# A change to a kernel

A Trainium2 kernel in raw Bass. Each change is traced through the code before it is run; then its result is given, and at the end why.

## The inputs

From the reference program:

~~~python
kernel_name = 'mk_audio_tower_d1_tok_audfeat512_r4_ec619f'
~~~

The reference program's inputs, by name, type and shape:

~~~text
x: float32 [32, 125, 64]
L0_tok_kernel: float32 [9, 64, 128]
L0_tok_bias: float32 [128]
L0_attn_Wk: float32 [128, 128]
L0_attn_bk: float32 [128]
L0_attn_Wv: float32 [128, 128]
L0_attn_bv: float32 [128]
L0_attn_Wq: float32 [128, 128]
L0_attn_bq: float32 [128]
L0_attn_Wo: float32 [128, 128]
L0_attn_bo: float32 [128]
L0_ffn_gate_w: float32 [8, 128]
L0_ffn_base_w1: float32 [8, 256, 128]
L0_ffn_spline_w1: float32 [8, 256, 128, 8]
L0_ffn_scaler_w1: float32 [8, 256, 128]
L0_ffn_base_w2: float32 [8, 256, 128]
L0_ffn_spline_w2: float32 [8, 256, 128, 8]
L0_ffn_scaler_w2: float32 [8, 256, 128]
L0_ffn_base_w3: float32 [8, 128, 256]
L0_ffn_spline_w3: float32 [8, 128, 256, 8]
L0_ffn_scaler_w3: float32 [8, 128, 256]
~~~

## The kernel

This version passes the check below. Parts that the changes do not touch are left out, as marked.

~~~python
from contextlib import ExitStack
import numpy as np
import concourse.bass as bass
from concourse import mybir
from concourse.alu_op_type import AluOpType as ALU
ACT = mybir.ActivationFunctionType
AX = mybir.AxisListType
F32 = mybir.dt.float32
I32 = mybir.dt.int32
U32 = mybir.dt.uint32
B, L, C = 32, 125, 64
K, D = 9, 128
S = L - K + 1
TOK = B * S
NE, TOPK, FF = 8, 2, 256
NB = 8
KC = NB + 1
NBLK = 6
BLK = KC * D
RAW = BLK + D
GB = 4
NG = B // GB
GT = GB * S
TAPS2 = (K + 1) // 2
TS = 128
NT = (TOK * TOPK + NE * (TS - 1)) // TS
REG = TOK + TS
RW = D + 2
WPG = NE * NBLK // NG
EPS_LN = 1e-5
# ... lines 31 to 37 stand in the diff
                  ("dump", 1), ("token", B), ("tile", NT + 1), ("half", GB), ("minushalf", GB),
                  ("b_tok", D), ("b_v", D), ("b_o", D), ("region", NE)):
    _cols[_name] = (_at, _at + _n)
    _at += _n
NCONST = _at
def constants():
# ... lines 44 to 46 left out
    put("ident", np.eye(D))
    s, t = np.arange(S)[:, None], np.arange(S)[None, :]
    put("decay", np.where(t > s, 0.1 * 0.9 ** np.maximum(t - 1 - s, 0), 0.0))
    put("before", (s < t).astype(np.float32))
    put("ones", np.ones((D, D)))
    put("expert", np.tile(np.arange(NE), (D, 1)))
    put("padrow", np.arange(NE)[None, :] * REG + np.arange(D)[:, None])
    put("dump", TOK + np.arange(D)[:, None])
    put("token", np.arange(B)[None, :] * S + np.arange(D)[:, None])
    put("tile", np.tile(np.arange(NT + 1), (D, 1)))
    put("half", np.full((D, GB), 0.5))
    put("minushalf", np.full((D, GB), -0.5))
    put("region", np.tile(np.arange(NE) * REG, (D, 1)))
    return c
def audio_tower(nc, x2, wconv, wattn, battn, wgate, wraw, consts, out):
    with ExitStack() as ctx:
        groups_memory = ExitStack()
        held_by = [ctx]
        def sb(name, shape, dt=F32):
            return held_by[0].enter_context(nc.sbuf_tensor(name, shape, dt))
        def ps(name, shape):
            return ctx.enter_context(nc.psum_tensor(name, shape, F32))
        def sem(name):
            return ctx.enter_context(nc.semaphore(name))
        w_scaled = nc.dram_tensor("w_scaled", (NE * NBLK, D, BLK), F32).ap()
        routed = nc.dram_tensor("routed", (NE * REG + TS, RW), F32).ap()
        cst = sb("cst", [D, NCONST])
        def const(name, rows=D):
            return cst[0:rows, _cols[name][0]:_cols[name][1]]
# ... lines 76 to 80 left out
        padrow = sb("padrow", [D, RW])
        padf = sb("padf", [D, NE])
        padi = sb("padi", [D, NE], I32)
        cnt_i = sb("cnt_i", [D, NE], I32)
        nt_i = sb("nt_i", [D, NE], I32)
# ... lines 86 to 88 left out
        first = sb("first", [D, NE])
        base = sb("base", [D, NE + 1])
        past = sb("past", [1, NT + 1, NE])
        past_n = sb("past_n", [1, NT + 1])
        is_e = sb("is_e", [1, NT + 1, NE + 1])
        rs_e = sb("rs_e", [1, NT + 1, NE + 1])
        rs_f = sb("rs_f", [1, NT + 1])
        eidx = sb("eidx", [1, NT + 1])
        expert9 = sb("expert9", [1, NE + 1])
        tile_row = sb("tile_row", [1, NT + 1], I32)
        tile_blk = sb("tile_blk", [1, NT + 1], I32)
        tile_new = sb("tile_new", [1, NT + 1], I32)
# ... lines 101 to 129 left out
        rows = [sb(f"rows{p}", [S, GB, TOPK, RW]) for p in range(2)]
# ... lines 131 to 134 left out
        topf = [sb(f"topf{p}", [S, GB, TOPK]) for p in range(2)]
# ... lines 136 to 138 left out
        oh = [[sb(f"oh{k}{p}", [S, GB, NE]) for p in range(2)] for k in range(TOPK)]
# ... lines 140 to 142 left out
        placek = [[sb(f"placek{k}{p}", [S, GB, NE]) for p in range(2)] for k in range(TOPK)]
        posf = [sb(f"posf{p}", [S, GB, TOPK]) for p in range(2)]
        pos = [sb(f"pos{p}", [S, GB * TOPK], I32) for p in range(2)]
        start_at = [sb(f"start_at{p}", [D, NE]) for p in range(2)]
        wst = [sb(f"wst{i}", [D, RAW]) for i in range(3)]
# ... lines 148 to 165 stand in the diff
            return b[0:S, 0:GB * n].rearrange("p (b n) -> p b n", b=GB)
        conv_ps = [tokens(bank[p], D) for p in range(2)]
        xnT_ps = bank[2][:, 0:GT]
# ... lines 169 to 178 left out
        hid_ps = [[bank[2 * p + i][:, 0:2 * TS].rearrange("p (k n) -> p k n", k=2) for i in range(2)]
                  for p in range(2)]
        y_ps = [bank[4 + p][:, 0:D] for p in range(2)]
        xT_ps = [bank[6 + p][:, 0:TS] for p in range(2)]
        n_ld = sem("params_loaded")
        s = {n: sem(n) for n in (
# ... lines 185 to 189 left out
            "x2_ready", "x2_copied", "ids_ready", "x2T_done", "x2T_ready", "logits_done", "lg_ready",
            "top_ready", "topi_ready", "topf_ready", "dlg_ready", "e2_ready", "e21_ready", "gate1_ready",
            "gate2_ready", "oh1_ready", "oh2_ready", "chosen_ready", "cum_ready", "places_done",
# ... lines 193 to 216 stand in the diff
            return 8 * each * (n - p + 2)
        NPARAM = 5
        def held(eng):
            eng.wait_ge(n_ld, 16 * NPARAM)
        def sp_group(sp, g, p):
# ... lines 222 to 225 left out
            sp.dma_start(xs[p][:], x2[:, bass.ds(g * GB * L, GB * L)]).then_inc(x_loaded[p], 16)
        def sp_weights(sp, g):
            for i in range(WPG):
                n = g * WPG + i
                sp.wait_ge(s["w_scaled_up"], n + 1)
                sp.dma_start(w_scaled[bass.ds(n, 1)].rearrange("o p c -> (o p) c"),
                             wst[i % 3][:, 0:BLK]).then_inc(w_stored[i % 3], 16)
                if isinstance(g, int) and not 3 <= n + 2 < NE * NBLK:
                    continue
                q = (i - 1) % 3
                if due(16 * (g * (WPG // 3) + (i + 2) // 3)):
                    sp.wait_ge(w_stored[q], 16 * (g * (WPG // 3) + (i + 2) // 3))
                sp.dma_start(wst[q][:], wraw[bass.ds(n + 2, 1)].rearrange("o p c -> (o p) c")
                             ).then_inc(w_loaded[q], 16)
        def sp_h2(sp, g, p):
            sp.wait_ge(s["h2_ready"], g + 1)
            sp.dma_start(out[bass.ds(g * GT, GT)].rearrange("(b t) d -> t b d", b=GB), h2[p][:]
                         ).then_inc(h2_stored[p], 16)
        def dve_weights(dve, g):
            for i in range(WPG):
                n = g * WPG + i
# ... lines 247 to 253 stand in the diff
            if due(g):
                pe.wait_ge(s["wsq_ready"], g)
            for b in range(GB):
                pe.matmul(wsq_ps[:, b:b + 1], xq4[p][:, b * L:b * L + S], const("ones")[:, 0:1],
                          start=True, stop=False)
                mm = pe.matmul(wsq_ps[:, b:b + 1], xq[p][0:C, b * L + K - 1:b * L + K - 1 + S],
                               const("ones")[0:C, 0:1], start=False, stop=True)
            mm.then_inc(s["window_sums"], 1)
        def pe_conv(pe, g, p, b):
            if b == 0:
                pe.wait_ge(x_loaded[p], nth(g, p))
                if due(g - 1):
                    pe.wait_ge(s["tanh_done"], g - 1)
            for j in range(TAPS2):
                n = D if j < TAPS2 - 1 else C
                mm = pe.matmul(conv_ps[p][:, b, :], xs[p][0:n, b * L + 2 * j:b * L + 2 * j + S],
                               wc[0:n, j * D:(j + 1) * D], start=(j == 0), stop=(j == TAPS2 - 1))
            if b == GB - 1:
                mm.then_inc(s["conv_done"], 1)
        def pe_xnT(pe, g, p):
# ... lines 274 to 276 left out
            for b in range(GB):
                mm = pe.transpose(xnT_ps[:, b * S:(b + 1) * S], xn[p][:, b, :], const("ident", S)[:, 0:S])
            mm.then_inc(s["xnT_done"], 1)
        def pe_qkv(pe, g, p):
# ... lines 281 to 289 left out
            for b in range(GB):
                mm = pe.matmul(v_ps[:, b, :], xnT[p][:, b * S:(b + 1) * S], wa[:, D:2 * D],
                               start=True, stop=True)
            mm.then_inc(s["qkv_done"], 1)
        def pe_scores(pe, g, p):
            pe.wait_ge(s["qT_ready"], g + 1)
            pe.wait_ge(s["kT_ready"], g + 1)
            for b in range(GB):
                mm = pe.matmul(at_ps[:, b, :], kT[p][:, b * S:(b + 1) * S], qT[p][:, b * S:(b + 1) * S],
                               start=True, stop=True)
            mm.then_inc(s["scores_done"], 1)
        def pe_mem(pe, g, p):
            pe.wait_ge(s["am_ready"], g + 1)
            pe.wait_ge(s["v_ready"], g + 1)
            for b in range(GB):
                mm = pe.matmul(memT_ps[:, b * S:(b + 1) * S], v[p][:, b, :], am[p][:, b, :],
                               start=True, stop=True)
            mm.then_inc(s["mem_done"], 1)
        def pe_o(pe, g, p):
            pe.wait_ge(s["memT_ready"], g + 1)
            for b in range(GB):
                mm = pe.matmul(o_ps[:, b, :], memT[p][:, b * S:(b + 1) * S], wa[:, 3 * D:4 * D],
                               start=True, stop=True)
            mm.then_inc(s["o_done"], 1)
        def pe_x2T(pe, g, p):
# ... lines 315 to 319 left out
            for b in range(GB):
                mm = pe.transpose(x2T_ps[:, b * S:(b + 1) * S], rows[p][:, b, 0, 0:D],
                                  const("ident", S)[:, 0:S])
            mm.then_inc(s["x2T_done"], 1)
        def pe_logits(pe, g, p):
            pe.wait_ge(s["x2T_ready"], g + 1)
            for b in range(GB):
                mm = pe.matmul(lg_ps[:, b, :], x2T[p][:, b * S:(b + 1) * S], wg[:], start=True, stop=True)
            mm.then_inc(s["logits_done"], 1)
# ... lines 329 to 333 left out
        def act_square(act, g, p):
            act.wait_ge(x_loaded[p], nth(g, p))
# ... lines 336 to 339 left out
            nc.scalar.activation(xq[p][:], xs[p][:], ACT.Square).then_inc(s["x_squared"], 1)
        def act_tanh(act, g, p):
# ... lines 342 to 345 left out
            for b in range(GB):
                a = nc.scalar.activation(y[p][:, b, :], conv_ps[p][:, b, :], ACT.Tanh,
                                         scale=wscale[p][:, b:b + 1])
            a.then_inc(s["tanh_done"], 1)
        def act_xnT(act, g, p):
# ... lines 351 to 353 left out
            nc.scalar.activation(xnT[p][:], xnT_ps, ACT.Copy).then_inc(s["xnT_ready"], 1)
        def act_qk(act, g, p):
# ... lines 356 to 358 left out
            nc.scalar.activation(qT[p][:], qT_ps, ACT.Identity, bias=ba[:, 1:2]).then_inc(s["qT_ready"], 1)
            nc.scalar.activation(kT[p][:], kT_ps, ACT.Identity, bias=ba[:, 0:1]).then_inc(s["kT_ready"], 1)
        def act_memT(act, g, p):
# ... lines 362 to 364 left out
            nc.scalar.activation(memT[p][:], memT_ps, ACT.Copy).then_inc(s["memT_ready"], 1)
        def act_x2(act, g, p):
            act.wait_ge(s["x2_ready"], g + 1)
            if due(nth(g - 2, p, GB * TOPK)):
                act.wait_ge(rows_sent[p], nth(g - 2, p, GB * TOPK))
            nc.scalar.activation(rows[p][:, :, 1, 0:D], rows[p][:, :, 0, 0:D], ACT.Copy
                                 ).then_inc(s["x2_copied"], 1)
        def act_x2T(act, g, p):
# ... lines 373 to 375 left out
            nc.scalar.activation(x2T[p][:], x2T_ps, ACT.Copy).then_inc(s["x2T_ready"], 1)
# ... lines 377 to 381 left out
        def pool_sq(pool, g, p):
            w2, w4 = GB * L - 2, GB * L - 6
# ... lines 384 to 393 left out
        def pool_wnorm(pool, g, p):
# ... lines 395 to 397 left out
            pool.tensor_tensor(wnorm[p][:], wsq[p][:], const("half", S), ALU.pow).then_inc(s["wnorm_ready"], 1)
        def pool_bias(pool, g, p):
            pool.wait_ge(s["tanh_done"], g + 1)
            yb = const("b_tok", S).unsqueeze(1).broadcast_to([S, GB, D])
            pool.tensor_tensor(y[p][:], y[p][:], yb, ALU.add).then_inc(s["y_biased"], 1)
# ... lines 403 to 408 left out
        def pool_hb(pool, g, p):
# ... lines 410 to 413 left out
            pool.tensor_tensor(hb[p][:], h[p][:], ob, ALU.add).then_inc(s["hb_ready"], 1)
# ... lines 415 to 420 left out
        def pool_rows(pool, g, p):
# ... lines 422 to 428 left out
            for b in range(GB):
                for k in range(TOPK):
                    i = b * TOPK + k
                    pool.indirect_dma_start(routed, bass.IndirectOffsetOnAxis(pos[p][:, i:i + 1], 0),
                                            rows[p][:, b, k, :], None).then_inc(rows_sent[p], 16)
# ... lines 434 to 449 left out
        def dve_ln(dve, g, p, src, st, mv, ve, stats, aggr, var):
# ... lines 451 to 459 left out
            nc.vector.tensor_scalar(ve[p][:], mv[p][:, :, 1], EPS_LN, None, ALU.add).then_inc(s[var], 1)
# ... lines 461 to 477 left out
        def dve_v(dve, g, p):
# ... lines 479 to 481 left out
            nc.vector.tensor_tensor(v[p][:], v_ps, const("b_v", S).unsqueeze(1).broadcast_to([S, GB, D]),
                                    ALU.add).then_inc(s["v_ready"], 1)
        def dve_am(dve, g, p):
# ... lines 485 to 487 left out
            nc.vector.tensor_tensor(am[p][:], at_ps, const("decay", S).unsqueeze(1).broadcast_to([S, GB, S]),
                                    ALU.mult).then_inc(s["am_ready"], 1)
        def dve_h2(dve, g, p):
            dve.wait_ge(s["o_done"], g + 1)
            dve.wait_ge(s["hb_ready"], g + 1)
            if due(nth(g - 2, p)):
                dve.wait_ge(h2_stored[p], nth(g - 2, p))
            nc.vector.tensor_tensor(h2[p][:], o_ps, hb[p][:], ALU.add).then_inc(s["h2_ready"], 1)
# ... lines 496 to 499 left out
        def dve_x2(dve, g, p):
            dve.wait_ge(s["rstd2_ready"], g + 1)
            if due(nth(g - 2, p, GB * TOPK)):
                dve.wait_ge(rows_sent[p], nth(g - 2, p, GB * TOPK))
# ... lines 504 to 514 left out
        def dve_top(dve, g, p):
# ... lines 516 to 531 left out
            nc.vector.tensor_copy(topf[p][:], topi[p][:, :, 0:TOPK]).then_inc(s["topf_ready"], 1)
# ... lines 533 to 553 left out
        def dve_gates(dve, g, p):
            dve.wait_ge(s["e2_ready"], g + 1)
            nc.vector.tensor_scalar(e21[p][:], e2[p][:], 1.0, None, ALU.add).then_inc(s["e21_ready"], 1)
# ... lines 557 to 561 left out
        def dve_places(dve, g, p):
# ... lines 563 to 567 left out
            nc.vector.tensor_tensor(count[q][:], place_ps[:, GB, :], count[p][:], ALU.add
                                    ).then_inc(s["count_ready"], 1)
            dve.wait_ge(s["place_ready"], g + 1)
            for k in range(TOPK):
                i = nc.vector.tensor_tensor(placek[k][p][:], place[p][:], oh[k][p][:], ALU.mult)
            i.then_inc(s["placek_ready"], 1)
            dve.wait_ge(s["count_ready"], g + 1)
            nc.vector.tensor_tensor(start_at[q][:], count[q][:], const("region"), ALU.add
                                    ).then_inc(s["start_ready"], 1)
            dve.wait_ge(s["placek_ready"], g + 1)
            for k in range(TOPK):
                i = nc.vector.tensor_reduce(posf[p][:, :, k], placek[k][p][:], AX.X, ALU.add)
            i.then_inc(s["posf_ready"], 1)
            dve.wait_ge(s["posf_ready"], g + 1)
            if due(nth(g - 2, p, GB * TOPK)):
                dve.wait_ge(rows_sent[p], nth(g - 2, p, GB * TOPK))
            nc.vector.tensor_copy(pos[p][:].rearrange("p (b k) -> p b k", b=GB), posf[p][:]
                                  ).then_inc(s["pos_ready"], 1)
        def steps(engine_step, eng):
            n = NG
# ... lines 588 to 591 left out
            with eng.Fori(2, n // 2) as j:
# ... lines 593 to 598 left out
        def _(sp):
# ... lines 600 to 604 left out
            def step(par, g1, g2_, g3):
                if g1 is not None:
                    sp_group(sp, g1, par)
                    if isinstance(g1, int) and g1 == 0:
# ... lines 609 to 615 left out
            for i in range(3):
                sp.wait_ge(w_stored[i], 16 * NE * NBLK // 3)
            sp.wait_ge(s["tables_ready"], 1)
            for p in range(2):
                sp.wait_ge(rows_sent[p], nth(NG - 2 + p, p, GB * TOPK))
            sp.wait_ge(s["pad_sent"], 16 * (NE + 1))
# ... lines 622 to 631 stand in the diff
                if new is None:
                    sp.dma_start(dst, src).then_inc(blk_loaded[k], 16)
                else:
                    sp.dma_start(dst, src, cond=(new > 0)).then_inc(blk_loaded[k], 16)
            def tile_info(t):
# ... lines 637 to 660 stand in the diff
                sp.wait_ge(h2_stored[p], nth(NG - 2 + p, p))
        @block.tensor
        def _(pe):
# ... lines 664 to 687 left out
                if g3 is not None:
                    pe_places(pe, g3, par)
            steps(step, pe)
# ... lines 691 to 735 stand in the diff
            def step(par, g1, g2_, g3):
                if g1 is not None:
                    act_square(act, g1, par)
# ... lines 739 to 749 left out
                if g2_ is not None:
                    act_memT(act, g2_, 1 - par)
            steps(step, act)
# ... lines 753 to 814 stand in the diff
            pool.wait_ge(n_ld, 16 * NPARAM)
            def step(par, g1, g2_, g3):
                if g1 is not None:
# ... lines 818 to 828 left out
            pool.wait_ge(s["table"], NG * (GB - 1) + 2)
            for e in range(NE):
                pool.indirect_dma_start(routed, bass.IndirectOffsetOnAxis(padi[:, e:e + 1], 0),
                                        padrow[:], None).then_inc(s["pad_sent"], 16)
            pool.dma_start(routed[NE * REG:NE * REG + TS], padrow[:]).then_inc(s["pad_sent"], 16)
            pool.dma_start(out[TOK:TOK + TS], padrow[:, 0:D]).then_inc(s["dump_zeroed"], 16)
            pool.wait_ge(s["dump_zeroed"], 16)
            for p in range(2):
# ... lines 837 to 868 stand in the diff
        @block.vector
        def _(dve):
            dve.wait_ge(n_ld, 16 * NPARAM)
# ... lines 872 to 874 left out
            nc.vector.tensor_copy(start_at[0][:], const("region")).then_inc(s["setup"], 1)
            nc.vector.memset(padrow[:, 0:D + 1], 0.0).then_inc(s["setup"], 1)
            nc.vector.tensor_copy(padrow[:].bitcast(I32)[:, D + 1:D + 2], const("dump")).then_inc(s["setup"], 1)
            nc.vector.memset(expert9[:, NE:NE + 1], float(NE)).then_inc(s["setup"], 1)
            nc.vector.tensor_copy(expert9[:, 0:NE], const("expert", 1)).then_inc(s["setup"], 1)
# ... lines 880 to 906 left out
            done = [NG * (GB - 1)]
# ... lines 908 to 912 left out
            link(nc.vector.tensor_tensor(padf[:], const("padrow"), tot[:], ALU.add))
            link(nc.vector.tensor_copy(padi[:], padf[:]))
            link(nc.vector.tensor_scalar(cnt_i[:], tot[:], float(TS - 1), None, ALU.add))
            link(nc.vector.tensor_scalar(nt_i[:], cnt_i[:], TS.bit_length() - 1, None, ALU.logical_shift_right))
# ... lines 917 to 919 left out
            for d in (1, 2, 4):
                link(nc.vector.tensor_copy(b[:, 0:d], a[:, 0:d]))
                link(nc.vector.tensor_tensor(b[:, d:NE], a[:, d:NE], a[:, 0:NE - d], ALU.add))
                a, b = b, a
            end = a
            link(nc.vector.tensor_tensor(first[:], end[:], nt_f[:], ALU.subtract))
            link(nc.vector.scalar_tensor_tensor(base[:, 0:NE], first[:], -float(TS), const("region"),
                                                ALU.mult, ALU.add))
            tiles = const("tile", 1)
            n1 = NT + 1
            link(nc.vector.tensor_tensor(past[:], tiles.unsqueeze(2).broadcast_to([1, n1, NE]),
                                         end[0:1].unsqueeze(1).broadcast_to([1, n1, NE]), ALU.is_ge))
            link(nc.vector.tensor_reduce(past_n[:], past[:], AX.X, ALU.add))
            link(nc.vector.tensor_tensor(is_e[:], expert9[:].unsqueeze(1).broadcast_to([1, n1, NE + 1]),
                                         past_n[:].unsqueeze(2).broadcast_to([1, n1, NE + 1]), ALU.is_equal))
            link(nc.vector.tensor_tensor(rs_e[:], is_e[:], base[0:1].unsqueeze(1).broadcast_to([1, n1, NE + 1]),
                                         ALU.mult))
            link(nc.vector.scalar_tensor_tensor(rs_e[:, :, NE], tiles, -float(TS), is_e[:, :, NE],
                                                ALU.mult, ALU.mult))
            link(nc.vector.scalar_tensor_tensor(rs_e[:, :, NE], is_e[:, :, NE], float(NE * REG),
                                                rs_e[:, :, NE], ALU.mult, ALU.add))
            link(nc.vector.tensor_reduce(rs_f[:], rs_e[:], AX.X, ALU.add))
            link(nc.vector.scalar_tensor_tensor(rs_f[:], tiles, float(TS), rs_f[:], ALU.mult, ALU.add))
            link(nc.vector.tensor_copy(tile_row[:], rs_f[:]))
            link(nc.vector.tensor_scalar(eidx[:], past_n[:], float(NE - 1), float(NBLK), ALU.min, ALU.mult))
            link(nc.vector.tensor_copy(tile_blk[:], eidx[:]))
# ... lines 946 to 999 stand in the diff
           L0_ffn_scaler_w3):
    import concourse.bacc as bacc
# ... lines 1002 to 1013 left out
    for name, bias in (("b_tok", L0_tok_bias), ("b_v", L0_attn_bv), ("b_o", L0_attn_bo)):
        consts[:, _cols[name][0]:_cols[name][1]] = np.asarray(bias)[None, :]
# ... lines 1016 to 1022 stand in the diff
        blocks(*(np.asarray(w) for w in (L0_ffn_spline_w1, L0_ffn_spline_w2, L0_ffn_spline_w3)), NB),
        blocks(*(np.asarray(w) for w in (L0_ffn_base_w1, L0_ffn_base_w2, L0_ffn_base_w3)), 1),
# ... lines 1025 to 1032 left out
    out = nc.dram_tensor("out_0", (TOK + TS, D), F32, kind="ExternalOutput").ap()
# ... lines 1034 to 1036 left out
~~~

## The check

Each version is built for the chip and then run in the instruction-level simulator with its race detector on. The run must end, and the outputs must be finite and agree with the reference within bounds. A version can fail by a data race, a semaphore race, a deadlock, NaN or inf, wrong values, a read of memory that it has not written, or a refusal by the build. The simulator fills memory that was never written with NaN and refuses most reads of bytes that still belong to an earlier tile.

## Change 1, to the kernel above

~~~diff
--- before.py
+++ after.py
@@ -31,7 +31,8 @@
 EPS_TOK = 1e-7
 LAM_HALF = 1.0 / (1.0 + EPS_TOK)
 H_GRID = 2.0 / 5
-assert NT % 2 == 0 and NG % 2 == 0 and WPG % 3 == 0
+ROOT3 = 3.0 ** 0.5
+assert NT % 2 == 0 and NG % 2 == 0 and WPG == NBLK
 _cols = {}
 _at = 0
 for _name, _n in (("ident", D), ("decay", S), ("before", S), ("ones", D), ("expert", NE), ("padrow", NE),
@@ -148,18 +149,23 @@
         groups_memory.close()
         held_by[0] = ctx
         wb = [sb(f"wb{k}", [D, KC, D]) for k in range(NBLK)]
-        xr = [sb(f"xr{p}", [TS, RW]) for p in range(2)]
-        gate = [sb(f"gate{p}", [TS, 1]) for p in range(2)]
-        number = [sb(f"number{p}", [TS, 1], I32) for p in range(2)]
-        u = [[sb(f"u{c}{p}", [D, TS]) for p in range(2)] for c in range(3)]
-        th = [sb(f"th{c}", [D, TS]) for c in range(3)]
-        feat = [[sb(f"feat{c}{p}", [D, KC, TS]) for p in range(2)] for c in range(3)]
-        fa = [sb(f"fa{c}", [D, NB, TS]) for c in range(3)]
-        fm2 = [sb(f"fm2{c}", [D, NB, TS]) for c in range(3)]
-        fr1 = [sb(f"fr1{c}", [D, NB, TS]) for c in range(3)]
-        fs2 = [sb(f"fs2{c}", [D, NB, TS]) for c in range(3)]
-        fs1 = [sb(f"fs1{c}", [D, NB, TS]) for c in range(3)]
-        g2 = [sb(f"g2{i}", [D, TS]) for i in range(2)]
+        xr = [sb(f"xr{p}", [TS, D]) for p in range(2)]
+        tag = [sb(f"tag{p}", [TS, 2]) for p in range(2)]
+        u_in = [sb(f"u_in{p}", [D, TS]) for p in range(2)]
+        th_in = sb("th_in", [D, TS])
+        feat_in = [sb(f"feat_in{p}", [D, KC, TS]) for p in range(2)]
+        dist_in = sb("dist_in", [D, NB, TS])
+        z_in = sb("z_in", [D, NB, TS])
+        a2_in = sb("a2_in", [D, NB, TS])
+        z2_in = sb("z2_in", [D, NB, TS])
+        u_mid = sb("u_mid", [D, 2, TS])
+        th_mid = sb("th_mid", [D, 2, TS])
+        feat_mid = [sb(f"feat_mid{p}", [D, KC, 2, TS]) for p in range(2)]
+        dist_mid = sb("dist_mid", [D, NB, 2, TS])
+        m_mid = sb("m_mid", [D, NB, 2, TS])
+        a2_mid = sb("a2_mid", [D, NB, 2, TS])
+        z2_mid = sb("z2_mid", [D, NB, 2, TS])
+        g2 = sb("g2", [D, 2, TS])
         ye = [sb(f"ye{p}", [TS, D]) for p in range(2)]
         bank = [ps(f"bank{i}", [D, 512]) for i in range(8)]
         def tokens(b, n):
@@ -193,24 +199,18 @@
             "place_ready", "placek_ready", "posf_ready", "pos_ready", "count_ready", "start_ready",
             "w_scaled_up", "setup", "table", "tables_ready",
             "pad_sent", "dump_zeroed",
-            "tags_ready", "xT_done", "hidden_done", "g2_ready", "expert_out", "ye_ready", "out_added", "pool_goes_on")}
+            "xT_done", "hidden_done", "g2_ready", "u_in_ready", "dist_in_ready", "z_in_ready", "th_in_ready",
+            "a2_in_ready", "z2_in_ready", "x_in_ready", "y_in_ready", "silu_in_ready", "feat_in_ready",
+            "u_mid_ready", "dist_mid_ready", "m_mid_ready", "th_mid_ready", "a2_mid_ready", "z2_mid_ready",
+            "x_mid_ready", "y_mid_ready", "silu_mid_ready", "feat_mid_ready", "half_used", "ye_ready", "out_added", "pool_goes_on")}
         x_loaded = [sem(f"x_loaded{p}") for p in range(2)]
         h2_stored = [sem(f"h2_stored{p}") for p in range(2)]
         rows_sent = [sem(f"rows_sent{p}") for p in range(2)]
         row_loaded = [sem(f"row_loaded{p}") for p in range(2)]
+        tag_loaded = [sem(f"tag_loaded{p}") for p in range(2)]
         w_loaded = [sem(f"w_loaded{i}") for i in range(3)]
         w_stored = [sem(f"w_stored{i}") for i in range(3)]
         blk_loaded = [sem(f"blk_loaded{k}") for k in range(NBLK)]
-        u_ready = [sem(f"u_ready{c}") for c in range(3)]
-        abs_ready = [sem(f"abs_ready{c}") for c in range(3)]
-        m2_ready = [sem(f"m2_ready{c}") for c in range(3)]
-        r1_ready = [sem(f"r1_ready{c}") for c in range(3)]
-        s1_ready = [sem(f"s1_ready{c}") for c in range(3)]
-        s2_ready = [sem(f"s2_ready{c}") for c in range(3)]
-        th_ready = [sem(f"th_ready{c}") for c in range(3)]
-        c1_ready = [sem(f"c1_ready{c}") for c in range(3)]
-        c2_ready = [sem(f"c2_ready{c}") for c in range(3)]
-        feat_ready = [sem(f"feat_ready{c}") for c in range(3)]
         def due(n):
             return not isinstance(n, int) or n > 0
         def nth(n, p, each=1):
@@ -247,7 +247,7 @@
                 dve.wait_ge(w_loaded[i % 3], 16 * (g * (WPG // 3) + i // 3 + 1))
                 w3 = wst[i % 3][:, 0:NB * D].rearrange("p (c o) -> p c o", c=NB)
                 scaler = wst[i % 3][:, BLK:RAW].unsqueeze(1).broadcast_to([D, NB, D])
-                nc.vector.scalar_tensor_tensor(w3, w3, -1.0 / 6.0, scaler, ALU.mult, ALU.mult
+                nc.vector.scalar_tensor_tensor(w3, w3, 1.0 / 6.0 if i < 4 else -1.0 / 6.0, scaler, ALU.mult, ALU.mult
                                                ).then_inc(s["w_scaled_up"], 1)
         def pe_window(pe, g, p):
             pe.wait_ge(s["sq_quads"], g + 1)
@@ -622,10 +622,8 @@
             def load_rows(t, p):
                 if due(t - 1):
                     sp.wait_ge(s["xT_done"], t - 1)
-                if due(t - 1):
-                    sp.wait_ge(s["tags_ready"], t - 1)
                 r = sp.value_load(tile_row[0:1, bass.ds(t, 1)], min_val=0, max_val=NE * REG)
-                sp.dma_start(xr[p][:], routed[bass.ds(r, TS)]).then_inc(row_loaded[p], 16)
+                sp.dma_start(xr[p][:], routed[bass.ds(r, TS), 0:D]).then_inc(row_loaded[p], 16)
             def load_block(k, blk, new):
                 src = w_scaled[bass.ds(blk + k, 1)].rearrange("o p c -> (o p) c")
                 dst = wb[k][:].rearrange("p c o -> p (c o)")
@@ -637,24 +635,38 @@
                 return (sp.value_load(tile_blk[0:1, bass.ds(t, 1)], min_val=0, max_val=(NE - 1) * NBLK),
                         sp.value_load(tile_new[0:1, bass.ds(t, 1)], min_val=0, max_val=1))
             load_rows(0, 0)
+            load_rows(1, 1)
             blk0 = sp.value_load(tile_blk[0:1, 0:1], min_val=0, max_val=(NE - 1) * NBLK)
             for k in range(NBLK):
                 load_block(k, blk0, None)
-            load_rows(1, 1)
-            def tile(t, p, more=True):
-                if more:
-                    load_rows(t + 2, p)
-                blk, new = tile_info(t + 1)
+            def first_blocks(t):
+                blk, new = tile_info(t)
                 for k in range(4):
-                    sp.wait_ge(s["hidden_done"], 4 * t + k + 1)
+                    sp.wait_ge(s["hidden_done"], 4 * (t - 1) + k + 1)
                     load_block(k, blk, new)
+            def last_blocks(t):
+                blk, new = tile_info(t)
                 for k in range(4, NBLK):
-                    sp.wait_ge(s["expert_out"], t + 1)
+                    sp.wait_ge(s["half_used"], 2 * (t - 1) + k - 3)
                     load_block(k, blk, new)
-            with sp.Fori(0, NT // 2 - 1) as j:
-                tile(j * 2, 0)
-                tile(j * 2 + 1, 1)
-            tile(NT - 2, 0, more=False)
+            load_rows(2, 0)
+            first_blocks(1)
+            load_rows(3, 1)
+            first_blocks(2)
+            load_rows(4, 0)
+            first_blocks(3)
+            load_rows(5, 1)
+            with sp.Fori(2, NT // 2 - 1) as j:
+                for p in range(2):
+                    last_blocks(j * 2 + p - 3)
+                    first_blocks(j * 2 + p)
+                    load_rows(j * 2 + p + 2, p)
+            last_blocks(NT - 5)
+            first_blocks(NT - 2)
+            last_blocks(NT - 4)
+            first_blocks(NT - 1)
+            for t in range(NT - 3, NT):
+                last_blocks(t)
             for k in range(NBLK):
                 sp.wait_ge(blk_loaded[k], 16 * NT)
             for p in range(2):
@@ -691,45 +703,47 @@
             def turn_x(t, p):
                 pe.wait_ge(row_loaded[p], nth(t, p))
                 if due(t - 1):
-                    pe.wait_ge(u_ready[0], t - 1)
-                pe.transpose(xT_ps[p], xr[p][:, 0:D], const("ident")).then_inc(s["xT_done"], 1)
+                    pe.wait_ge(s["u_in_ready"], t - 1)
+                pe.transpose(xT_ps[p], xr[p][:], const("ident")).then_inc(s["xT_done"], 1)
             def hidden(t, p):
-                pe.wait_ge(feat_ready[0], t + 1)
+                pe.wait_ge(s["feat_in_ready"], t + 1)
+                pe.wait_ge(s["silu_in_ready"], t + 1)
+                if due(t - 1):
+                    pe.wait_ge(s["u_mid_ready"], t - 1)
                 for k in range(4):
                     pe.wait_ge(blk_loaded[k], 16 * (t + 1))
-                    if k % 2 == 0:
-                        if due(t - 1):
-                            pe.wait_ge(u_ready[1 + k // 2], t - 1)
                     for c in range(KC):
-                        mm = pe.matmul(hid_ps[p][k // 2][:, k % 2, :], wb[k][:, c, :], feat[0][p][:, c, :],
+                        mm = pe.matmul(hid_ps[p][k // 2][:, k % 2, :], wb[k][:, c, :], feat_in[p][:, c, :],
                                        start=(c == 0), stop=(c == KC - 1))
                     mm.then_inc(s["hidden_done"], 1)
             def last_layer(t, p):
+                pe.wait_ge(s["feat_mid_ready"], t + 1)
+                pe.wait_ge(s["silu_mid_ready"], t + 1)
                 if due(t - 1):
                     pe.wait_ge(s["ye_ready"], t - 1)
                 for f in range(2):
                     pe.wait_ge(blk_loaded[4 + f], 16 * (t + 1))
-                    pe.wait_ge(feat_ready[1 + f], t + 1)
                     for c in range(KC):
-                        mm = pe.matmul(y_ps[p], feat[1 + f][p][:, c, :], wb[4 + f][:, c, :],
+                        mm = pe.matmul(y_ps[p], feat_mid[p][:, c, f, :], wb[4 + f][:, c, :],
                                        start=(f == 0 and c == 0), stop=(f == 1 and c == KC - 1))
-                mm.then_inc(s["expert_out"], 1)
+                    mm.then_inc(s["half_used"], 1)
+            def tile_step(t, p):
+                turn_x(t + 2, p)
+                if due(t - 2):
+                    last_layer(t - 3, 1 - p)
+                hidden(t, p)
             turn_x(0, 0)
             turn_x(1, 1)
-            hidden(0, 0)
-            def pair(t):
-                turn_x(t + 2, 0)
-                hidden(t + 1, 1)
-                last_layer(t, 0)
-                turn_x(t + 3, 1)
-                hidden(t + 2, 0)
-                last_layer(t + 1, 1)
-            pair(0)
-            with pe.Fori(1, NT // 2 - 1) as j:
-                pair(j * 2)
-            hidden(NT - 1, 1)
-            last_layer(NT - 2, 0)
-            last_layer(NT - 1, 1)
+            for t in range(4):
+                tile_step(t, t % 2)
+            with pe.Fori(2, NT // 2 - 1) as j:
+                tile_step(j * 2, 0)
+                tile_step(j * 2 + 1, 1)
+            for t in range(NT - 2, NT):
+                last_layer(t - 3, (t - 3) % 2)
+                hidden(t, t % 2)
+            for t in range(NT - 3, NT):
+                last_layer(t, t % 2)
         @block.scalar
         def _(act):
             act.wait_ge(n_ld, 16 * NPARAM)
@@ -753,62 +767,89 @@
             def turn(t, p):
                 act.wait_ge(s["xT_done"], t + 1)
                 if due(t - 1):
-                    act.wait_ge(feat_ready[0], t - 1)
-                nc.scalar.activation(u[0][p][:], xT_ps[p], ACT.Copy, scale=0.5).then_inc(u_ready[0], 1)
-            def features(c, t, p):
-                act.wait_ge(u_ready[c], t + 1)
-                if due(t):
-                    act.wait_ge(r1_ready[c], t)
-                if due(t):
-                    act.wait_ge(m2_ready[c], t)
+                    act.wait_ge(s["silu_in_ready"], t - 1)
+                nc.scalar.activation(u_in[p][:], xT_ps[p], ACT.Copy, scale=0.5).then_inc(s["u_in_ready"], 1)
+            def distances(u, dist):
                 for i in range(NB):
-                    a = nc.scalar.activation(fa[c][:, i, :], u[c][p][:], ACT.Abs,
-                                             scale=2.0 / H_GRID, bias=1.0 / H_GRID - (i - 1))
-                a.then_inc(abs_ready[c], 1)
-                act.wait_ge(abs_ready[c], t + 1)
-                if due(t):
-                    act.wait_ge(c1_ready[c], t)
-                nc.scalar.activation(fr1[c][:], fa[c][:], ACT.Relu, scale=-1.0, bias=1.0
-                                     ).then_inc(r1_ready[c], 1)
-                if due(t):
-                    act.wait_ge(feat_ready[c], t)
-                nc.scalar.activation(th[c][:], u[c][p][:], ACT.Tanh).then_inc(th_ready[c], 1)
-                act.wait_ge(r1_ready[c], t + 1)
-                nc.scalar.activation(fs1[c][:], fr1[c][:], ACT.Square, scale=2.0).then_inc(s1_ready[c], 1)
-                act.wait_ge(m2_ready[c], t + 1)
-                nc.scalar.activation(fs2[c][:], fm2[c][:], ACT.Square).then_inc(s2_ready[c], 1)
-            def half_hidden(t, p, i):
-                act.wait_ge(s["hidden_done"], 4 * t + 2 * i + 2)
-                if due(t):
-                    act.wait_ge(u_ready[1 + i], t)
-                nc.scalar.activation(g2[i][:], hid_ps[p][i][:, 1, :], ACT.Copy, scale=0.5
-                                     ).then_inc(s["g2_ready"], 1)
+                    a = nc.scalar.activation(dist[:, i], u[:], ACT.Abs, scale=2.0 / H_GRID,
+                                             bias=1.0 / H_GRID - (i - 1))
+                return a
+            def start_in(t, p):
+                act.wait_ge(s["u_in_ready"], t + 1)
+                if due(t):
+                    act.wait_ge(s["z_in_ready"], t)
+                distances(u_in[p], dist_in).then_inc(s["dist_in_ready"], 1)
+                if due(t):
+                    act.wait_ge(s["silu_in_ready"], t)
+                nc.scalar.activation(th_in[:], u_in[p][:], ACT.Tanh).then_inc(s["th_in_ready"], 1)
+                act.wait_ge(s["dist_in_ready"], t + 1)
+                if due(t):
+                    act.wait_ge(s["y_in_ready"], t)
+                nc.scalar.activation(z_in[:], dist_in[:], ACT.Relu, scale=-1.0, bias=2.0
+                                     ).then_inc(s["z_in_ready"], 1)
+            def squares_in(t):
+                act.wait_ge(s["z_in_ready"], t + 1)
+                if due(t):
+                    act.wait_ge(s["feat_in_ready"], t)
+                nc.scalar.activation(a2_in[:], z_in[:], ACT.Square, scale=-ROOT3, bias=2 * ROOT3
+                                     ).then_inc(s["a2_in_ready"], 1)
+                nc.scalar.activation(z2_in[:], z_in[:], ACT.Square).then_inc(s["z2_in_ready"], 1)
+            def half_of_h2(t, p):
+                act.wait_ge(s["hidden_done"], 4 * t + 4)
+                if due(t):
+                    act.wait_ge(s["u_mid_ready"], t)
+                nc.scalar.activation(g2[:], hid_ps[p][1], ACT.Copy, scale=0.5).then_inc(s["g2_ready"], 1)
+            def start_mid(t):
+                act.wait_ge(s["u_mid_ready"], t + 1)
+                if due(t):
+                    act.wait_ge(s["m_mid_ready"], t)
+                distances(u_mid, dist_mid).then_inc(s["dist_mid_ready"], 1)
+                if due(t):
+                    act.wait_ge(s["silu_mid_ready"], t)
+                nc.scalar.activation(th_mid[:], u_mid[:], ACT.Tanh).then_inc(s["th_mid_ready"], 1)
+            def squares_mid(t):
+                act.wait_ge(s["m_mid_ready"], t + 1)
+                if due(t):
+                    act.wait_ge(s["feat_mid_ready"], t)
+                nc.scalar.activation(a2_mid[:], m_mid[:], ACT.Square, scale=ROOT3, bias=2 * ROOT3
+                                     ).then_inc(s["a2_mid_ready"], 1)
+                nc.scalar.activation(z2_mid[:], m_mid[:], ACT.Square).then_inc(s["z2_mid_ready"], 1)
             def gated(t, p):
-                act.wait_ge(s["expert_out"], t + 1)
-                act.wait_ge(s["tags_ready"], t + 1)
-                if due(16 * (t - 1)):
+                act.wait_ge(s["half_used"], 2 * t + 2)
+                act.wait_ge(tag_loaded[p], nth(t, p))
+                if due(t - 1):
                     act.wait_ge(s["out_added"], 16 * (t - 1))
-                nc.scalar.activation(ye[p][:], y_ps[p], ACT.Copy, scale=gate[p][:]
+                nc.scalar.activation(ye[p][:], y_ps[p], ACT.Copy, scale=tag[p][:, 0:1]
                                      ).then_inc(s["ye_ready"], 1)
-            turn(0, 0)
-            features(0, 0, 0)
-            def tile(t, p, last=False, before=True):
-                if not last:
-                    turn(t + 1, 1 - p)
-                    features(0, t + 1, 1 - p)
-                half_hidden(t, p, 0)
-                features(1, t, p)
-                if before:
-                    gated(t - 1, 1 - p)
-                half_hidden(t, p, 1)
-                features(2, t, p)
-            tile(0, 0, before=False)
-            tile(1, 1)
-            tile(2, 0)
-            with act.Fori(1, NT // 2 - 1) as j:
-                tile(j * 2 + 1, 1)
-                tile(j * 2 + 2, 0)
-            tile(NT - 1, 1, last=True)
+            def tile_step(t, p):
+                if due(t - 1):
+                    squares_mid(t - 2)
+                if due(t):
+                    half_of_h2(t - 1, 1 - p)
+                    start_mid(t - 1)
+                if due(t - 2):
+                    gated(t - 3, 1 - p)
+                if not isinstance(t, int) or t + 2 < NT:
+                    turn(t + 2, p)
+                    start_in(t + 2, p)
+                    squares_in(t + 2)
+            for t in range(2):
+                turn(t, t)
+                start_in(t, t)
+                squares_in(t)
+            for t in range(4):
+                tile_step(t, t % 2)
+            with act.Fori(2, NT // 2 - 1) as j:
+                tile_step(j * 2, 0)
+                tile_step(j * 2 + 1, 1)
+            tile_step(NT - 2, 0)
+            tile_step(NT - 1, 1)
+            squares_mid(NT - 2)
+            half_of_h2(NT - 1, 1)
+            start_mid(NT - 1)
+            gated(NT - 3, 1)
+            squares_mid(NT - 1)
+            gated(NT - 2, 0)
             gated(NT - 1, 1)
         @block.gpsimd
         def _(pool):
@@ -837,32 +878,31 @@
                 pool.wait_ge(h2_stored[p], nth(NG - 2 + p, p))
             def add(t, p):
                 pool.wait_ge(s["ye_ready"], t + 1)
-                if due(16 * t):
+                if due(t):
                     pool.wait_ge(s["out_added"], 16 * t)
                 pool.sem_inc(s["pool_goes_on"], 1)
-                pool.indirect_dma_start(out, bass.IndirectOffsetOnAxis(
-                    number[p][:], 0), ye[p][:], None, compute_op=ALU.add
-                ).then_inc(s["out_added"], 16)
-            def tags(t, p):
-                pool.wait_ge(row_loaded[p], nth(t, p))
+                pool.indirect_dma_start(out, bass.IndirectOffsetOnAxis(tag[p][:, 1:2].bitcast(I32), 0),
+                                        ye[p][:], None, compute_op=ALU.add).then_inc(s["out_added"], 16)
+            def load_tags(t, p):
+                r = pool.value_load(tile_row[0:1, bass.ds(t, 1)], min_val=0, max_val=NE * REG)
                 if due(t - 1):
-                    pool.wait_ge(s["ye_ready"], t - 1)
-                if due(16 * (t - 1)):
                     pool.wait_ge(s["out_added"], 16 * (t - 1))
                 pool.sem_inc(s["pool_goes_on"], 1)
-                pool.tensor_copy(gate[p][:], xr[p][:, D:D + 1])
-                pool.tensor_copy(number[p][:], xr[p][:, D + 1:D + 2].bitcast(I32)).then_inc(s["tags_ready"], 1)
-            tags(0, 0)
-            tags(1, 1)
+                pool.dma_start(tag[p][:], routed[bass.ds(r, TS), D:RW]).then_inc(tag_loaded[p], 16)
+            for i in range(2):
+                pool.wait_ge(rows_sent[i], nth(NG - 2 + i, i, GB * TOPK))
+            pool.wait_ge(s["pad_sent"], 16 * (NE + 1))
+            pool.wait_ge(s["tables_ready"], 1)
+            load_tags(0, 0)
+            load_tags(1, 1)
             add(0, 0)
-            tags(2, 0)
+            load_tags(2, 0)
             add(1, 1)
-            tags(3, 1)
+            load_tags(3, 1)
             with pool.Fori(1, NT // 2 - 1) as j:
-                add(j * 2, 0)
-                tags(j * 2 + 2, 0)
-                add(j * 2 + 1, 1)
-                tags(j * 2 + 3, 1)
+                for p in range(2):
+                    add(j * 2 + p, p)
+                    load_tags(j * 2 + p + 2, p)
             add(NT - 2, 0)
             add(NT - 1, 1)
             pool.wait_ge(s["out_added"], 16 * NT)
@@ -946,54 +986,64 @@
             link(nc.vector.memset(tile_new[:, 0:1], 1))
             nc.vector.tensor_tensor(tile_new[:, 1:n1], eidx[:, 1:n1], eidx[:, 0:n1 - 1], ALU.not_equal
                                     ).then_inc(s["tables_ready"], 1)
-            def cut(c, t):
-                dve.wait_ge(abs_ready[c], t + 1)
-                if due(t):
-                    dve.wait_ge(c2_ready[c], t)
-                if due(t):
-                    dve.wait_ge(s2_ready[c], t)
-                nc.vector.tensor_scalar(fm2[c][:], fa[c][:], 2.0, 2.0, ALU.min, ALU.subtract
-                                        ).then_inc(m2_ready[c], 1)
-            def features(c, t, p):
-                cut(c, t)
-                dve.wait_ge(th_ready[c], t + 1)
-                if c == 0 and due(t - 1):
+            def silu(th, u, feat):
+                return nc.vector.scalar_tensor_tensor(feat, th, 1.0, u, ALU.add, ALU.mult)
+            def finish_in(t, p):
+                dve.wait_ge(s["th_in_ready"], t + 1)
+                if due(t - 1):
                     dve.wait_ge(s["hidden_done"], 4 * (t - 1))
-                elif due(t - 1):
-                    dve.wait_ge(s["expert_out"], t - 1)
-                nc.vector.scalar_tensor_tensor(feat[c][p][:, NB, :], th[c][:], 1.0, u[c][p][:],
-                                               ALU.add, ALU.mult)
-                dve.wait_ge(s1_ready[c], t + 1)
-                nc.vector.tensor_tensor(fs1[c][:], fs1[c][:], fr1[c][:], ALU.mult).then_inc(c1_ready[c], 1)
-                dve.wait_ge(s2_ready[c], t + 1)
-                nc.vector.tensor_tensor(fs2[c][:], fs2[c][:], fm2[c][:], ALU.mult).then_inc(c2_ready[c], 1)
-                dve.wait_ge(c1_ready[c], t + 1)
-                dve.wait_ge(c2_ready[c], t + 1)
-                nc.vector.tensor_tensor(feat[c][p][:, 0:NB, :], fs1[c][:], fs2[c][:], ALU.add
-                                        ).then_inc(feat_ready[c], 1)
-            def product(t, p, i):
-                dve.wait_ge(s["g2_ready"], 2 * t + i + 1)
+                silu(th_in[:], u_in[p][:], feat_in[p][:, NB]).then_inc(s["silu_in_ready"], 1)
+                dve.wait_ge(s["a2_in_ready"], t + 1)
+                nc.vector.tensor_tensor(a2_in[:], a2_in[:], z_in[:], ALU.mult).then_inc(s["x_in_ready"], 1)
+                dve.wait_ge(s["z2_in_ready"], t + 1)
+                nc.vector.tensor_tensor(z2_in[:], z2_in[:], z_in[:], ALU.mult).then_inc(s["y_in_ready"], 1)
+                dve.wait_ge(s["x_in_ready"], t + 1)
+                dve.wait_ge(s["y_in_ready"], t + 1)
+                nc.vector.scalar_tensor_tensor(feat_in[p][:, 0:NB], a2_in[:], 4.0, z2_in[:], ALU.subtract,
+                                               ALU.min, reverse0=True).then_inc(s["feat_in_ready"], 1)
+            def product(t, p):
+                dve.wait_ge(s["g2_ready"], t + 1)
+                if due(t):
+                    dve.wait_ge(s["silu_mid_ready"], t)
+                nc.vector.tensor_tensor(u_mid[:], hid_ps[p][0], g2[:], ALU.mult).then_inc(s["u_mid_ready"], 1)
+            def cut_mid(t, p):
+                dve.wait_ge(s["dist_mid_ready"], t + 1)
+                nc.vector.tensor_scalar(m_mid[:], dist_mid[:], 2.0, 2.0, ALU.min, ALU.subtract
+                                        ).then_inc(s["m_mid_ready"], 1)
+                dve.wait_ge(s["th_mid_ready"], t + 1)
                 if due(t - 1):
-                    dve.wait_ge(feat_ready[1 + i], t - 1)
+                    dve.wait_ge(s["half_used"], 2 * (t - 1))
+                silu(th_mid[:], u_mid[:], feat_mid[p][:, NB]).then_inc(s["silu_mid_ready"], 1)
+            def finish_mid(t, p):
+                dve.wait_ge(s["a2_mid_ready"], t + 1)
+                nc.vector.tensor_tensor(a2_mid[:], a2_mid[:], m_mid[:], ALU.mult).then_inc(s["x_mid_ready"], 1)
+                dve.wait_ge(s["z2_mid_ready"], t + 1)
+                nc.vector.tensor_tensor(z2_mid[:], z2_mid[:], m_mid[:], ALU.mult).then_inc(s["y_mid_ready"], 1)
+                dve.wait_ge(s["x_mid_ready"], t + 1)
+                dve.wait_ge(s["y_mid_ready"], t + 1)
+                nc.vector.scalar_tensor_tensor(feat_mid[p][:, 0:NB], a2_mid[:], -4.0, z2_mid[:], ALU.subtract,
+                                               ALU.max, reverse0=True).then_inc(s["feat_mid_ready"], 1)
+            def tile_step(t, p):
+                if due(t):
+                    product(t - 1, 1 - p)
+                if not isinstance(t, int) or t + 1 < NT:
+                    finish_in(t + 1, 1 - p)
                 if due(t - 1):
-                    dve.wait_ge(th_ready[1 + i], t - 1)
-                nc.vector.tensor_tensor(u[1 + i][p][:], hid_ps[p][i][:, 0, :], g2[i][:], ALU.mult
-                                        ).then_inc(u_ready[1 + i], 1)
-            features(0, 0, 0)
-            def tile(t, p, last=False):
-                if not last:
-                    features(0, t + 1, 1 - p)
-                product(t, p, 0)
-                features(1, t, p)
-                product(t, p, 1)
-                features(2, t, p)
-            tile(0, 0)
-            tile(1, 1)
-            tile(2, 0)
-            with dve.Fori(1, NT // 2 - 1) as j:
-                tile(j * 2 + 1, 1)
-                tile(j * 2 + 2, 0)
-            tile(NT - 1, 1, last=True)
+                    finish_mid(t - 2, p)
+                if due(t):
+                    cut_mid(t - 1, 1 - p)
+            finish_in(0, 0)
+            for t in range(4):
+                tile_step(t, t % 2)
+            with dve.Fori(2, NT // 2 - 1) as j:
+                tile_step(j * 2, 0)
+                tile_step(j * 2 + 1, 1)
+            tile_step(NT - 2, 0)
+            tile_step(NT - 1, 1)
+            product(NT - 1, 1)
+            finish_mid(NT - 2, 0)
+            cut_mid(NT - 1, 1)
+            finish_mid(NT - 1, 1)
 def kernel(x, L0_tok_kernel, L0_tok_bias, L0_attn_Wk, L0_attn_bk, L0_attn_Wv, L0_attn_bv, L0_attn_Wq, L0_attn_bq,
            L0_attn_Wo, L0_attn_bo, L0_ffn_gate_w, L0_ffn_base_w1, L0_ffn_spline_w1, L0_ffn_scaler_w1,
            L0_ffn_base_w2, L0_ffn_spline_w2, L0_ffn_scaler_w2, L0_ffn_base_w3, L0_ffn_spline_w3,
@@ -1016,7 +1066,7 @@
     def blocks(w1, w2, w3, tail):
         def first(w, half):
             return w[:, half * D:(half + 1) * D]
-        parts = [first(w1, 0), first(w2, 0), first(w1, 1), first(w2, 1), w3[:, :, :D], w3[:, :, D:]]
+        parts = [first(w1, 0), first(w1, 1), first(w2, 0), first(w2, 1), w3[:, :, :D], w3[:, :, D:]]
         a = np.stack([p.reshape(NE, D, D, tail).transpose(0, 2, 3, 1) for p in parts], axis=1)
         return a.reshape(NE * NBLK, D, tail * D)
     wraw = np.concatenate([
~~~

### Trace

1. Hunks in order.
 - Header: `ROOT3`, and the assert becomes `WPG == NBLK`.
 - Buffers: `xr` narrows to D columns. `tag` replaces `gate`/`number`. Per-column sets become `*_in` and two-half `*_mid` sets.
 - Semaphores: thirty per-c ones plus `tags_ready` and `expert_out` go; 21 names plus `tag_loaded[2]` come.
 - `dve_weights`: the sign depends on `i`.
 - SP: `load_rows`, `first_blocks`, `last_blocks` and the loop bounds.
 - PE: `turn_x`, `hidden`, `last_layer`, `tile_step`; banks 0-7.
 - Act: new steps. Pool: `load_tags` by DMA. DVE: new steps.
 - `blocks`: the order of `parts`.

2. Constants: S=117, TOK=3744, NT=(7488+1016)//128=66, NG=8, WPG=48/8=6=NBLK. The assert holds, and with n=g*6+i, `i` is the block's place within its expert. Blocks 0..3 get +1/6 and blocks 4, 5 get -1/6. Base columns lie outside `w3` and stay unscaled.

3. Is the in spline right? z=relu(2-a). `a2_in` = (−√3z+2√3)² = 3(2−z)², then times z. The result is min(4−3(2−z)²z, z³). Since z³−4(z−1)³ = 4−3(2−z)²z, min picks z³ for z<1 and the other for z>1; both equal 6B. With +1/6 this is B. At z=0 it gives min(4,0)=0.

4. Mid: m=min(a,2)−2=−z. `a2_mid`=3(2−z)², times m gives −3(2−z)²z. `-4.0` reversed subtract gives −4+3(2−z)²z, and max with −z³ gives −6B. Weights 4, 5 carry −1/6, so the signs agree. `silu` is (tanh(u)+1)·u with u=x/2, as needed.

5. Do the block order and the banks agree? Parts are now w1h0, w1h1, w2h0, w2h1. `hid_ps[p][k // 2][:, k % 2, :]` puts both w1 halves in bank 2p and both w2 halves in 2p+1. `g2` halves `hid_ps[p][1]`, and the product takes `hid_ps[p][0]`. Half f feeds `feat_mid[p][:, c, f, :]` against `wb[4 + f]`, matching w3's halves. The start flag for k=1 clears bits of the bank, but the k=0 group is already complete.

6. Space: old phase-two buffers besides `wb` are 96800 bytes per partition; the new ones are 1024+16+1024+512+9216+16384+1024+1024+18432+32768+1024+1024=83472. It shrinks. Operands: `product` has one PSUM input. The DVE and Act patterns have at most three free dimensions, [8,2,128]. The skill does not say anything of the builder's `reverse0`.

7. SP coverage. Rows: 0, 1, 2, 3, 4, 5, then the loop j=2..31 (t=4..63) loads 6..65. First blocks: 1, 2, 3, then 4..63, then 64, 65. Last blocks: t−3 gives 1..60, then 61, 62, 63, 64, 65. Each `blk_loaded[k]` reaches 16·66. Overwrite guards: `first_blocks(t)` waits 4(t−1)+k+1, which is hidden(t−1) block k done. `last_blocks(t)` waits 2(t−1)+1 or +2, the matching half of last_layer(t−1). At most one load per `blk_loaded` semaphore is in flight, since the consumer waited for the previous.

8. PE coverage: turn_x 0, 1, then 2..65; hidden 0..65; last_layer 0 at t=3, 1..60 in the loop, then 61, 62, and 63..65. Guards: `turn_x(t)` waits `u_in_ready` t−1, so xT bank of t−2 has been read. `hidden(t)` waits `u_mid_ready` t−1; product(t−2) itself followed `g2_ready`, so both banks are free. `last_layer(t)` waits `ye_ready` t−1, freeing the y bank. No bank is shared by live engines.

9. In-side buffers. `u_in[p]` is rewritten after `silu_in_ready` t−1, and that silu followed tanh and distances. `dist_in` is rewritten after `z_in_ready` t. `z_in` is rewritten after `y_in_ready` t; x precedes y in the strict-FIFO DVE queue and y follows both squares. `a2_in`/`z2_in` wait `feat_in_ready` t. `feat_in[p]` is rewritten after `hidden_done` 4(t−1), meaning hidden(t−2). Does the matmul see the NB column? Yes, `silu_in_ready` t+1 is awaited.

10. Mid-side buffers. `u_mid` waits `silu_mid_ready` t, which follows tanh and the distances. `g2` waits `u_mid_ready` t. `dist_mid` waits `m_mid_ready` t, `th_mid` waits `silu_mid_ready` t. Suspicion: `cut_mid` has no wait on Act's readers of `m_mid`. In the DVE `tile_step`, finish_mid(t−2) comes before cut_mid(t−1) and has waited `a2_mid_ready` and `z2_mid_ready` t−1, as well as x and y. The tail keeps that order: finish_mid(64), cut_mid(65). `feat_mid[p]` waits `half_used` 2(t−1), last_layer(t−2).

11. Tags: Pool waits `rows_sent`, `pad_sent` and `tables_ready` before reading `tile_row` and `routed`. `load_tags(t)` waits 16(t−1), so adds 0..t−2 are done, and add(t−2) followed the gated read by `ye_ready`. In the loop t=2: add(2), tags(4) waits 48; last trip add(62), tags(64), add(63), tags(65). add(t) reads the index column; gated(t) awaited `tag_loaded[p]` at 16, 32, ..., so the data landed. The Trainium skill's DMA page says only the full count proves landing; every wait here is for the full multiple, with one load per slot in flight.

12. Memory handed over from the groups: `tag` starts 28672 bytes into the region, and Pool does not wait `w_stored`. `wst` is the last of the group buffers. `rows` alone takes 8320 bytes per partition, and many buffers near 2 KB in pairs precede `wst`, so overlap with it is improbable; lines 101-129 are left out, and that sum cannot be closed. `h2_stored` is awaited in Pool before `load_tags`.

13. Deadlock, middle step t. PE turn_x(t+2) needs SP rows after last_blocks(t−3), which needs last_layer(t−4), and first_blocks(t), which needs hidden(t−1); both are PE step t−1. last_layer(t−3) needs finish_mid(t−3), DVE step t−1. DVE product(t−1) needs half_of_h2(t−1), early in Act step t. Act start_in(t+2) needs finish_in(t+1), which follows only that product. cut_mid(t−1) needs start_mid(t−1) and last_layer(t−3). gated(t−3) needs last_layer(t−3) and tags(t−3), behind add(t−5). No cycle.

14. Ends. Start: Act start_in(1) needs finish_in(0), which DVE issues first. PE t=3 last_layer(0) needs feat_mid(0), from DVE step 2. Tail: Act squares_mid(64), half_of_h2(65), start_mid(65), gated(63), squares_mid(65), gated(64), gated(65). DVE cut_mid(65) waits `half_used` 128, last_layer(63), which PE issues after hidden(65), with last_blocks(63) unconditional on later steps. It drains.

15. Weighing: arithmetic, counts, parities and slot reuse all close. The riskiest new access is Pool's DMA into `tag[p]`, closed by `pool.wait_ge(s["out_added"], 16 * (t - 1))` and the opening waits. What remains is the unseen layout of the group memory and `reverse0`. The forecast is that the version passes.

Verdict before the run: it passes the check (chance of passing: 87 in 100).

### Result

The version passed the check.

## Why change 1 passed

A near version failed with a data race:

~~~text
RaceCondition: Single-core race (core 0)
WRITE(u_mid) without proper synchronization with prior op READ(u_mid) which is DVE instruction #619, but this WRITE is only synchronized with DVE instructions through #618.
Prior Instruction I-4644 : DVE TensorScalarPtr wait:S[th_mid_ready]>=1 out=[dt.float32@feat_mid0_set+2048:[[2304, 128], [1, 256]]] in=[dt.float32@th_mid_set:[[256, 128], [1, 256]], 1, dt.float32@u_mid_set:[[256, 128], [1, 256]]] op0=AluOpType.add reverse0=False op1=AluOpType.mult reverse1=False apply_transpose=False is_tensor_scalar_addr=False is_scalar_tensor_tensor=True is_tensor_tensor_scan=False negate_second_output=False  update:S[silu_mid_ready]++1
[cut]
~~~

From that version to this one:

~~~diff
--- before.py
+++ after.py
@@ -1005,5 +1005,5 @@
                 dve.wait_ge(s["g2_ready"], t + 1)
                 if due(t):
-                    dve.wait_ge(s["th_mid_ready"], t)
+                    dve.wait_ge(s["silu_mid_ready"], t)
                 nc.vector.tensor_tensor(u_mid[:], hid_ps[p][0], g2[:], ALU.mult).then_inc(s["u_mid_ready"], 1)
             def cut_mid(t, p):
~~~

The version holds because each single-buffered mid tensor is rewritten only after a wait on its last reader. The tightest place is `u_mid`. Act reads it in `distances(u_mid, dist_mid)` and in the Tanh. The DVE reads it last, in `silu(th_mid[:], u_mid[:], feat_mid[p][:, NB])`, and that instruction increments `silu_mid_ready`. `product` then waits `dve.wait_ge(s["silu_mid_ready"], t)` before it writes `u_mid` for tile t. Because silu itself waited on `th_mid_ready`, this one wait covers the Act readers too.

The near version waited on `th_mid_ready` instead. That covers Act's reads, but not the DVE's own. The message names instruction #619, the TensorScalarPtr that reads `u_mid_set` and updates `silu_mid_ready`, and says that the WRITE is synchronized only through #618. Program order on the DVE did not satisfy the checker.

The deciding rule comes from the message: a DVE write over bytes that an earlier DVE instruction reads needs a wait covering that read, or an explicit drain. The skill's VectorE page measures only a same-engine read-after-write as unsafe. Other pages of the skill describe the ScalarE and VectorE queues as strict FIFO, and none states a measured harm for this write-after-read, so harm on a chip is unclear and not run.

The trace in hindsight. The forecast was right. Step 10 decided it: "`u_mid` waits `silu_mid_ready` t, which follows tanh and the distances", though it did not say that silu's own read on the DVE is what the wait must cover. The counts of step 1 stand: ten lists of three semaphores go, and ten in names, ten mid names and `half_used` make the 21 new names in `s`. Step 12 rested on left-out lines and a guess about overlap; the pass settles that for the simulator, along with step 6's doubt over `reverse0`.

To carry over. When a change merges double-buffered tensors into one, check that the wait before each rewrite covers the last reader, including a reader on the writing engine itself, and not just the other engine's reads.
